# A change to a kernel

A Trainium2 kernel in Tile. Each change is traced through the code before it is run; then its result is given, and at the end why.

## The inputs

From the reference program:

~~~python
kernel_name = 'mk_flamingo_gated_d1_seqx_r4_0f3247'
~~~

The reference program's inputs, by name, type and shape:

~~~text
x: float32 [16, 112, 256]
ctx_768: float32 [16, 375, 192]
mask_BxS2_bf1: bool [16, 375]
g_xattn: float32 [1]
g_ffn: float32 [1]
L0_xattn_Wq: float32 [256, 256]
L0_xattn_Wk: float32 [192, 256]
L0_xattn_Wv: float32 [192, 256]
L0_xattn_Wo: float32 [256, 256]
L0_ffn_router_w: float32 [8, 256]
L0_ffn_gate_w: float32 [8, 256, 512]
L0_ffn_gate_b: float32 [8, 512]
L0_ffn_up_w: float32 [8, 256, 512]
L0_ffn_up_b: float32 [8, 512]
L0_ffn_down_w: float32 [8, 512, 256]
L0_ffn_down_b: float32 [8, 256]
~~~

## The kernel

This version passes the check below. Parts that the changes do not touch are left out, as marked.

~~~python
from contextlib import ExitStack
import concourse.bass as bass
import concourse.tile as tile
from concourse import mybir
from concourse.masks import make_identity
from concourse._compat import with_exitstack
F32 = mybir.dt.float32
I32 = mybir.dt.int32
AF = mybir.ActivationFunctionType
ALU = mybir.AluOpType
AX = mybir.AxisListType
PSUM = bass.MemoryType.PSUM
def merge(*lists):
    order = [
        ((i + 0.5) / len(steps), n, i) for n, steps in enumerate(lists) for i in range(len(steps))
    ]
    for _, n, i in sorted(order):
        lists[n][i]()
@with_exitstack
def kernel_body(
    ctx: ExitStack,
    tc: tile.TileContext,
# ... lines 23 to 39 left out
):
    nc = tc.nc
    B, N, D = x.shape
    C, M = ctxT.shape[1], ctxT.shape[2]
    H, HD = 16, 16
    E, _, F = gate_w.shape
    KD = D // 128
    CW = C - 128
    NG = H // 4
    R_MAX, R_MASK = HD, HD + 1
    KC = 125
    NKC = M // KC
    NF = F // 128
    T = B * N
    TOP = 2
    BLK = 128
    CAP = T
    NBLK = TOP * T // BLK + E - 1
    BMAX = CAP // BLK
    FIRST = B - 5
    NA = -(-(TOP * FIRST * N - E * (BLK - 1)) // BLK)
    NB = NBLK - NA
    MAIN = NB - 3
    WB = 2 * F + D
    EPS = 1e-5
    BIG = 1e30
    PE, SP = mybir.EngineType.PE, mybir.EngineType.SP
    DVE, ACT = mybir.EngineType.DVE, mybir.EngineType.Activation
    POOL = mybir.EngineType.Pool
    const = ctx.enter_context(tc.tile_pool(name="const", bufs=1))
    small = ctx.enter_context(tc.tile_pool(name="small", bufs=2))
    wpool = ctx.enter_context(tc.tile_pool(name="w", bufs=1))
    dram = ctx.enter_context(tc.tile_pool(name="dram", bufs=1, space=bass.MemoryType.DRAM))
    normed = dram.tile([T, D], F32, name="normed", tag="normed")
    routed = dram.tile([E * CAP, 2], F32, name="routed", tag="routed")
    out_rows = out.rearrange("b n d -> (b n) d")
    bias_d = dram.tile([E, WB], F32, name="bias_d", tag="bias_d")
    wg = wpool.tile([128, E, KD, F], F32, name="wg", tag="wg")
    wu = wpool.tile([128, E, KD, F], F32, name="wu", tag="wu")
    wd = wpool.tile([128, E, NF, D], F32, name="wd", tag="wd")
    def load_w(e):
        return [
            lambda: nc.scalar.dma_start(
                out=wg[:, e], in_=gate_w[e].rearrange("(k p) f -> p k f", p=128)
            ),
            lambda: nc.scalar.dma_start(
                out=wu[:, e], in_=up_w[e].rearrange("(k p) f -> p k f", p=128)
            ),
            lambda: nc.scalar.dma_start(
                out=wd[:, e], in_=down_w[e].rearrange("(k p) d -> p k d", p=128)
            ),
        ]
    ident = const.tile([128, 128], F32)
    make_identity(nc, ident)
    mhalf = const.tile([128, 1], F32)
    nc.gpsimd.memset(mhalf, -0.5)
    tiny = const.tile([128, 1], F32)
    nc.gpsimd.memset(tiny, 1e-9)
    rwT = const.tile([128, KD, E], F32)
    ones = const.tile([128, 128], F32)
    nc.gpsimd.memset(ones, 1.0)
    ahead = const.tile([N, N], F32)
# ... lines 102 to 105 left out
    region = const.tile([128, E], F32)
    for e in range(E):
        nc.gpsimd.memset(region[:, e : e + 1], float(e * CAP))
    number_i = const.tile([N, B], I32)
    nc.gpsimd.iota(number_i, pattern=[[N, B]], base=0, channel_multiplier=1)
    number = const.tile([N, B], F32)
    nc.gpsimd.tensor_copy(number, number_i)
    lane_i = const.tile([128, 1], I32)
    nc.gpsimd.iota(lane_i, pattern=[[0, 1]], base=0, channel_multiplier=1)
    lane = const.tile([128, 1], F32)
    nc.gpsimd.tensor_copy(lane, lane_i)
    index_i = const.tile([128, NBLK], I32)
    nc.gpsimd.iota(index_i, pattern=[[1, NBLK]], base=0, channel_multiplier=0)
    index = const.tile([128, NBLK], F32)
    nc.gpsimd.tensor_copy(index, index_i)
    upto = const.tile([128, E, E], F32)
# ... lines 122 to 125 left out
    clear = const.tile([128, D], F32)
    nc.gpsimd.memset(clear, 0.0)
    counts = [const.tile([N, E], F32, name=f"counts{i}") for i in range(2)]
    nc.gpsimd.memset(counts[0], 0.0)
    with tc.tile_pool(name="lconst", bufs=1) as lc, tc.tile_pool(
        name="l2", bufs=2
    ) as l2, tc.tile_pool(name="pt", bufs=3) as ptp, tc.tile_pool(
        name="ps_s", bufs=2, space=PSUM
    ) as ps_s, tc.tile_pool(name="ps_m", bufs=3, space=PSUM) as ps_m, tc.tile_pool(
        name="ps_o", bufs=1, space=PSUM
    ) as ps_o, tc.manual_schedule(engines={PE, SP, DVE, ACT}), ExitStack() as room:
        ac = room.enter_context(tc.tile_pool(name="aconst", bufs=1))
        a2 = room.enter_context(tc.tile_pool(name="a2", bufs=2))
        early = ExitStack()
        early.enter_context(tc.manual_schedule(engines={POOL}))
        ctx_tiles, xas, xss = {}, {}, {}
        def load_wide(tile, rows, part, q=nc.sync):
            if part == 0:
                q.dma_start(out=tile[:, 0, :], in_=rows[:128])
            else:
                for i in range(2):
                    q.dma_start(out=tile[i * CW : (i + 1) * CW, 1, :], in_=rows[128:])
        def load_ctx(b, q=nc.sync):
            ctx_tiles[b] = a2.tile([128, 2, M], F32, name=f"c_{b}", tag="c", bufs=3)
            for part in range(2 if b else 0):
                load_wide(ctx_tiles[b], ctxT[b], part, q)
        def load_xa(b, q=nc.sync):
            xas[b] = a2.tile([N, D], F32, name=f"xa_{b}", tag="xa", bufs=3)
            q.dma_start(out=xas[b], in_=x[b])
        def load_xs(b):
            xss[b] = l2.tile([N, D], F32, name=f"xs_{b}", tag="xs", bufs=3)
            nc.sync.dma_start(out=xss[b], in_=x[b])
        mu = ac.tile([B, M], mybir.dt.uint8)
# ... lines 159 to 161 left out
        wk_sb = ac.tile([128, 2, D], F32)
# ... lines 163 to 166 left out
        wq_sb = ac.tile([128, KD, D], F32)
        nc.scalar.dma_start(out=wq_sb, in_=wq.rearrange("(k p) d -> p k d", p=128))
        load_wide(wk_sb, wk, 1, nc.scalar)
        table = ac.tile([128, 1], F32)
# ... lines 171 to 173 left out
        wv_sb = ac.tile([128, 2, D], F32)
        for part in range(2):
            load_wide(wv_sb, wv, part, nc.scalar)
        gates = const.tile([128, 2], F32)
        wo_sb = lc.tile([128, KD, D], F32)
        stage_b = ac.tile([128, 2, E * NF], F32, name="stage_b")
        def load_more():
            nc.sync.dma_start(out=gates[:, 0:1], in_=g_xattn.partition_broadcast(128))
            nc.sync.dma_start(out=gates[:, 1:2], in_=g_ffn.partition_broadcast(128))
            nc.sync.dma_start(out=wo_sb, in_=wo.rearrange("(k p) d -> p k d", p=128))
            nc.sync.dma_start(out=rwT, in_=routerT.rearrange("(k p) e -> p k e", p=128))
            nc.sync.dma_start(out=stage_b[:, 0, :], in_=gate_bT)
            nc.sync.dma_start(out=stage_b[:, 1, :], in_=up_bT)
            nc.sync.dma_start(out=bias_d[:, 2 * F :], in_=down_b)
            nc.sync.dma_start(
                out=routed.rearrange("(p r) w -> p (r w)", p=128),
                in_=clear[:, : E * CAP * 2 // 128],
            )
        id4 = ident.rearrange("p (r d) -> p r d", d=32)
        row_max = ac.tile([128, 1], F32)
        nc.vector.reduce_sum(row_max, id4[:, :, R_MAX], axis=AX.X)
        k_sb = [
            (lc if i == (B - 1) % 3 else ac).tile([128, NG, M], F32, name=f"k{i}")
            for i in range(3)
        ]
        v_sb = [
            (lc if i == (B - 1) % 2 else ac).tile([KC, NKC, H // 2, 3, HD], F32, name=f"v{i}")
            for i in range(2)
        ]
        q_sb = [ac.tile([128, NG, 2 * N], F32, name=f"q{i}") for i in range(2)]
        mt = ac.tile([N, NG, 4, 32], F32)
        def set_keys(i, copy):
            copy(
                k_sb[i].rearrange("p g m -> p (g m)"), row_max.to_broadcast([128, NG * M])
            )
        def set_queries(i):
            nc.gpsimd.tensor_copy(
                q_sb[i].rearrange("p g n -> p (g n)"), row_mask.to_broadcast([128, NG * 2 * N])
            )
        set_keys(0, nc.vector.tensor_copy)
        row_mask = ac.tile([128, 1], F32)
        nc.vector.reduce_sum(row_mask, id4[:, :, R_MASK], axis=AX.X)
        wqp = [ptp.tile([128, H, 32], F32, name=f"wqp{k}", tag="pt") for k in range(KD)]
        for k in range(KD):
            nc.gpsimd.memset(wqp[k], 0.0)
        scrap = lc.tile([1, 1], F32)
        iota_e = lc.tile([N, E], F32)
        valid = ac.tile([B, 1], F32)
        nc.vector.reduce_max(valid, mu, axis=AX.X)
        valid_b = ac.tile([B, 128], F32)
        nc.vector.tensor_copy(valid_b, valid.to_broadcast([B, 128]))
        low = ac.tile([B, 1], F32)
        nc.vector.tensor_scalar(low, valid, BIG, None, ALU.mult)
        warm = ps_m.tile([128, 512], F32, name="warm", tag="m")
        for _ in range(8):
            nc.tensor.matmul(warm[:, :128], lhsT=ident, rhs=ident, start=True, stop=True)
        vps = ps_m.tile([128, 512], F32, name="vps", tag="m")
        nc.tensor.transpose(vps[:, :B], valid_b, ident[:B, :B])
        q_scale = ac.tile([128, B], F32)
        mb = ac.tile([B, M], F32)
        tg = const.tile([128, 2], F32)
        def bias_rows():
            for i in range(2):
                bps = ps_m.tile([128, 512], F32, name=f"bps{i}", tag="m")
                nc.tensor.transpose(bps[: E * NF, :128], stage_b[:, i, :], ident)
                bsb = small.tile([E * NF, 128], F32, name=f"bsb{i}", tag=f"bsb{i}", bufs=1)
                nc.scalar.copy(bsb, bps[: E * NF, :128])
                nc.sync.dma_start(
                    out=bias_d[:, i * F : (i + 1) * F].rearrange("e (k p) -> e k p", p=128),
                    in_=bsb,
                )
        st = [{} for _ in range(B)]
        pairs = [{} for _ in range(B // 2)]
        def apart(ins, b, what):
            if b >= FIRST:
                tc.declare_no_dep(ins.ins, group=what + "_first", reason="rows of others")
                tc.add_to_no_dep_group(what + "_late", ins.ins)
        def first(ins, j, what):
            if j < NA:
                tc.declare_no_dep(ins.ins, group=what + "_late", reason="rows of others")
                tc.add_to_no_dep_group(what + "_first", ins.ins)
        def ln_stats(s, src):
            stats = small.tile([N, nc.vector.BN_STATS_DIM], F32, name="stats", tag="stats")
            nc.vector.bn_stats(stats, src)
            s["mv"] = small.tile([N, nc.vector.BN_AGGR_DIM], F32, name="mv", tag="mv", bufs=4)
            nc.vector.bn_aggr(s["mv"], stats)
            ve = small.tile([N, 1], F32, name="ve", tag="ve")
            nc.vector.tensor_scalar_add(ve, s["mv"][:, 1:2], EPS)
            s["rstd"] = small.tile([N, 1], F32, name="rstd", tag="rstd", bufs=4)
            nc.gpsimd.tensor_tensor(s["rstd"], ve, mhalf[:N], ALU.pow)
        def ln_apply(s, src, dst):
            nc.vector.tensor_scalar(
                dst, src, s["mv"][:, 0:1], s["rstd"], ALU.subtract, ALU.mult
            )
        def norm_a(b):
            ln_stats(st[b], xas[b])
        def norm_b(b):
            st[b]["xn"] = a2.tile([N, D], F32, name=f"xn_{b}", tag="xn")
            ln_apply(st[b], xas[b], st[b]["xn"])
        def turn_x(b):
            pr = pairs[b // 2]
            if b % 2 == 0:
                pr["xnT"] = a2.tile([128, KD, 2, N], F32, name=f"xnT_{b}", tag="xnT")
            ps = ps_m.tile([128, 512], F32, name=f"xt_{b}", tag="m")
# ... lines 278 to 289 left out
        def queries(b):
            pr, u = pairs[b // 2], b % 2
            ps = ps_m.tile([128, 512], F32, name=f"q_{b}", tag="m")
# ... lines 293 to 300 left out
            if u == 0:
                pr["qc"] = a2.tile([128, 2, 2 * N], F32, name=f"qc_{b}", tag="qc", bufs=1)
            nc.vector.tensor_copy(pr["qc"][:, u], ps[:, : 2 * N])
        def first_queries(u):
            q1 = pairs[0]["q1"] = q_sb[0]
            ps = ps_m.tile([128, 512], F32, name=f"fq_{u}", tag="m")
# ... lines 307 to 323 left out
        def spread_queries(b):
            if b % 2 == 0:
                return
            qc = pairs[b // 2]["qc"]
            q1 = pairs[b // 2]["q1"] = q_sb[b // 2 % 2]
            for r in range(4):
                for gh in range(2):
                    nc.sync.dma_start(
                        out=q1[32 * r : 32 * r + HD, gh : NG : 2, :],
                        in_=qc[64 * gh + 16 * r : 64 * gh + 16 * r + HD],
                    )
        def masks(b):
            for r in range(4):
                row = 32 * r + R_MASK
                nc.sync.dma_start(
                    out=k_sb[b % 3][row : row + 1],
                    in_=mb[b : b + 1].unsqueeze(1).to_broadcast([1, NG, M]),
                )
        def keys(b, j):
            c = ctx_tiles[b]
            if j == 0:
                st[b]["kc"] = a2.tile([128, 2, M], F32, name=f"kc_{b}", tag="kc", bufs=2)
            ps = st[b]["kp", j] = ps_m.tile([128, 512], F32, name=f"kp_{b}_{j}", tag="m")
            nc.tensor.matmul(
                ps[:, :M], lhsT=wk_sb[:, 0, j * 128 : (j + 1) * 128], rhs=c[:, 0, :],
                start=True, stop=False,
            )
        def keys_end(b):
            c = ctx_tiles[b]
            for j in range(2):
                rows = slice(j * CW, (j + 1) * CW)
                nc.tensor.matmul(
                    st[b]["kp", j][:, :M],
                    lhsT=wk_sb[rows, 1, j * 128 : (j + 1) * 128],
                    rhs=c[rows, 1, :],
                    start=False, stop=True,
                )
            for j in range(2):
                keys_out(b, j)
        def keys_out(b, j):
            ps = st[b]["kp", j]
            nc.scalar.copy(st[b]["kc"][:, j, :], ps[:, :M])
            if j == 1:
                spread_keys(b, 0)
                if b > 0:
                    spread_keys(b, 1)
        def spread_keys(b, gh, q=nc.sync):
            kt, kc = k_sb[b % 3], st[b]["kc"]
            for r in range(4):
                q.dma_start(
                    out=kt[32 * r : 32 * r + HD, gh : NG : 2, :],
                    in_=kc[64 * gh + 16 * r : 64 * gh + 16 * r + HD],
                )
        def values(b, chunks):
            ct = ctx_tiles[b]
            pss = []
            for c in chunks:
                ps = ps_m.tile([128, 512], F32, name=f"vp_{b}_{c}", tag="m")
# ... lines 382 to 385 left out
                )
            for i, (c, ps) in enumerate(zip(chunks, pss)):
                rows = slice(i * CW, (i + 1) * CW)
                nc.tensor.matmul(
# ... lines 390 to 399 left out
        def maxima(b, u):
            g, rp = divmod(u, 2)
            q1, kt = pairs[b // 2]["q1"], k_sb[b % 3]
            ps = ps_s.tile([128, 2, 512], F32, name=f"s_{b}_{u}", tag="s")
            def head(j):
                rows = slice(32 * (2 * rp + j), 32 * (2 * rp + j) + 32)
                nc.tensor.matmul(
                    ps[:N, j, :M],
                    lhsT=q1[rows, g, (b % 2) * N : (b % 2 + 1) * N],
                    rhs=kt[rows, g, :],
                    start=True,
                    stop=True,
                )
            def empty():
                nc.vector.reduce_max(
                    mt[:, g, 2 * rp : 2 * rp + 2, R_MAX], ps[:N, :, :M], axis=AX.X
                )
            return [lambda j=j: head(j) for j in range(2)], empty
        def q_less_max(b):
            ps = ps_m.tile([128, 512], F32, name=f"mt_{b}", tag="m")
# ... lines 420 to 425 left out
            st[b]["q2"] = l2.tile([128, NG, N], F32, name=f"q2_{b}", tag="q2")
# ... lines 427 to 432 left out
        def scores(b, u):
            c, rp = divmod(u, 2)
            q2, kt = st[b]["q2"], k_sb[b % 3]
            ps = ps_s.tile([128, 2, 512], F32, name=f"st_{b}_{u}", tag="s")
            def group(g):
                for j in range(2):
                    rows = slice(32 * (2 * rp + j), 32 * (2 * rp + j) + 32)
                    nc.tensor.matmul(
                        ps[:KC, j, g * N : (g + 1) * N],
                        lhsT=kt[rows, g, c * KC : (c + 1) * KC],
                        rhs=q2[rows, g, :],
                        start=True,
                        stop=True,
                    )
            def empty():
                pt = st[b][u] = ptp.tile([KC, 2, NG * N], F32, name=f"pt_{b}_{u}", tag="pt")
                nc.scalar.activation(pt, ps[:KC, :, : NG * N], AF.Exp)
            return [lambda g=g: group(g) for g in range(NG)], empty
        def both(i, first, second):
            units = [
                what(i + shift, u) for what, shift, u in (first, second) if 0 <= i + shift < B
            ]
            merge(*(steps for steps, _ in units))
            for _, empty in units:
                empty()
        def weighted(b, c):
            if c == 0:
                st[b]["o"] = ps_o.tile([128, 512], F32, name=f"o_{b}", tag="o")
# ... lines 461 to 472 left out
            if c == NKC - 1:
                st[b]["osb"] = l2.tile([128, NG * N], F32, name=f"osb_{b}", tag="osb", bufs=1)
                nc.scalar.copy(st[b]["osb"], o[:, : NG * N])
        def turn_o(b):
            s = st[b]
            ps = ps_m.tile([128, 512], F32, name=f"ot_{b}", tag="m")
# ... lines 479 to 483 left out
            rd = small.tile([N, H // 2, 2], F32, name="rd", tag="rd")
            nc.vector.reciprocal(rd, o4[:, :, 1:3, 0])
            s["on"] = l2.tile([N, H // 2, 2, HD], F32, name=f"on_{b}", tag="on", bufs=1)
# ... lines 487 to 492 left out
        def turn_on(b):
            s = st[b]
            ps = ps_m.tile([128, 512], F32, name=f"ont_{b}", tag="m")
            on = s["on"].rearrange("p h t d -> p (h t d)")
            for k in range(KD):
                nc.tensor.transpose(
                    ps[:, k * N : (k + 1) * N], on[:, k * 128 : (k + 1) * 128], ident[:N, :N]
                )
            s["onT"] = l2.tile([128, KD * N], F32, name=f"onT_{b}", tag="onT", bufs=1)
            nc.scalar.copy(s["onT"], ps[:, : KD * N])
        def project(b):
            s, xb = st[b], xss[b]
            ps = ps_m.tile([128, 512], F32, name=f"pr_{b}", tag="m")
# ... lines 506 to 518 left out
        def norm2(b):
            s = st[b]
            s["row"] = l2.tile([N, D], F32, name=f"row_{b}", tag="row")
            ln_apply(s, xss[b], s["row"])
            nc.sync.dma_start(out=normed[b * N : (b + 1) * N], in_=s["row"])
            s["ent"] = small.tile([N, TOP, 2], F32, name=f"ent_{b}", tag="ent", bufs=3)
            nc.gpsimd.tensor_copy(
                s["ent"][:, :, 0], number[:, b : b + 1].to_broadcast([N, TOP])
            )
        def turn_x2(b):
            s = st[b]
            ps = ps_m.tile([128, 512], F32, name=f"x2t_{b}", tag="m")
            for k in range(KD):
                nc.tensor.transpose(
                    ps[:, k * N : (k + 1) * N],
                    s["row"][:, k * 128 : (k + 1) * 128],
                    ident[:N, :N],
                )
            s["x2"] = l2.tile([128, KD * N], F32, name=f"x2_{b}", tag="x2", bufs=1)
            nc.scalar.copy(s["x2"], ps[:, : KD * N])
        def logits(b):
            s = st[b]
            lp = ps_m.tile([128, 512], F32, name=f"lg_{b}", tag="m")
# ... lines 542 to 546 left out
            mx = small.tile([N, 1], F32, name="mx", tag="mx")
            nc.vector.reduce_max(mx, lp[:N, :E], axis=AX.X)
            ex = small.tile([N, E], F32, name="ex", tag="ex")
            nc.vector.tensor_scalar(ex, lp[:N, :E], mx, None, ALU.subtract)
            s["exp_in"] = ex
        def logits_exp(b):
            s = st[b]
            s["ex"] = small.tile([N, E], F32, name="exx", tag="exx")
            nc.scalar.activation(s["ex"], s["exp_in"], AF.Exp)
        def choose(b):
            s = st[b]
            sm = small.tile([N, 1], F32, name="sm", tag="sm")
            nc.vector.reduce_sum(sm, s["ex"], axis=AX.X)
            nc.vector.reciprocal(sm, sm)
            pr = small.tile([N, E], F32, name="pr", tag="pr")
            nc.vector.tensor_scalar(pr, s["ex"], sm, None, ALU.mult)
            top = small.tile([N, 8], F32, name="top", tag="top")
            nc.vector.max(top, pr)
            which = small.tile([N, 8], mybir.dt.uint32, name="which", tag="which")
            nc.vector.max_index(which, top, pr)
            tot = small.tile([N, 1], F32, name="tot", tag="tot")
# ... lines 568 to 574 left out
            own = small.tile([N, TOP], F32, name="own", tag="own")
            nc.vector.tensor_copy(own, which[:, 0:TOP])
            s["ch"] = small.tile([N, TOP, E], F32, name="ch", tag="ch")
# ... lines 578 to 583 left out
            s["sel"] = small.tile([N, E], F32, name="sel", tag="sel")
            nc.vector.tensor_tensor(s["sel"], s["ch"][:, 0], s["ch"][:, 1], ALU.add)
        def place(b):
            s = st[b]
            pos = ps_m.tile([128, 512], F32, name=f"pos_{b}", tag="m")
# ... lines 589 to 593 left out
            at = small.tile([N, E], F32, name="at", tag="at")
            nc.vector.tensor_tensor(at, pos[:N, :E], region[:N], ALU.add)
            both = small.tile([N, TOP, E], F32, name="both", tag="both")
# ... lines 597 to 599 left out
            picked = small.tile([N, TOP], F32, name="picked", tag="picked")
            nc.vector.reduce_sum(picked, both, axis=AX.X)
            slot = small.tile([N, TOP], I32, name="slot", tag="slot")
# ... lines 603 to 633 left out
        def tm(t, m):
            return both, (scores, -1, t), (maxima, 0, m)
# ... lines 636 to 700 left out
        def row_counts():
            ps = ps_m.tile([128, 512], F32, name="cps", tag="m")
            nc.tensor.matmul(
                ps[:, :E], lhsT=ones[:N, :], rhs=counts[plan["n"] % 2], start=True, stop=True
            )
            return ps[:, :E]
        def sums_of(rows, factor, out, name):
            sums = lc.tile([128, E, E], F32, name=name)
            nc.vector.scalar_tensor_tensor(
                sums, upto, factor, rows.unsqueeze(1).to_broadcast([128, E, E]),
                ALU.mult, ALU.mult,
            )
            nc.vector.reduce_sum(out, sums, axis=AX.X)
        def whole_blocks(nb, count, most, name):
            more = lc.tile([128, E, most], F32, name=name)
            full = [128, E, most]
            nc.vector.scalar_tensor_tensor(
                more,
                index[:, 1 : most + 1].unsqueeze(1).to_broadcast(full),
                float(BLK),
                count.unsqueeze(2).to_broadcast(full),
                ALU.mult,
                ALU.is_le,
            )
            nc.vector.reduce_sum(nb, more, axis=AX.X)
        first_a = lc.tile([128, NA], I32)
        expert_a = lc.tile([128, NA], I32)
        base_a = lc.tile([128, E], F32)
        taken = lc.tile([128, E], F32)
        behind = lc.tile([128, E], F32)
        nb_a = lc.tile([128, E], F32)
        end_a = lc.tile([128, E], F32)
        begin_a = lc.tile([128, E], F32)
        past_a = lc.tile([128, NA, E], F32)
        own_a = lc.tile([128, NA, E], F32)
        at_a = lc.tile([128, NA], F32)
# ... lines 737 to 739 left out
            def rows():
                plan["n"] = FIRST
                pa["count"] = row_counts()
# ... lines 743 to 772 left out
        def plan_taken():
            nc.vector.tensor_scalar(behind, begin_a, float(NA), None, ALU.min)
            nc.vector.scalar_tensor_tensor(
                taken, end_a, float(NA), behind, ALU.min, ALU.subtract
            )
            nc.vector.scalar_tensor_tensor(
                behind, taken, float(BLK), region, ALU.mult, ALU.add
            )
        bs = [{} for _ in range(NBLK)]
        ents = lc.tile([BLK, NBLK, 2], F32, name="ents")
        toks = lc.tile([BLK, NBLK], I32, name="toks")
        LEAD = 4
        columns = {"a": (first_a, expert_a)}
        def of_block(j):
            return ("a", j) if j < NA else ("b", j - NA)
        def load_list(j):
            which, n = of_block(j)
            at = nc.values_load(
                columns[which][0][0:1, n : n + 1],
                engines=[SP], min_val=0, max_val=E * CAP - BLK,
            )
            first(
                nc.sync.dma_start(out=ents[:, j, :], in_=routed[bass.ds(at, BLK), :]), j, "lists"
            )
        def tokens(j, n):
            nc.vector.tensor_copy(toks[:, j : j + n], ents[:, j : j + n, 0])
        def gather(j):
            bs[j]["x"] = ptp.tile([BLK, D], F32, name=f"x_{j}", tag="x", bufs=LEAD + 1)
            nc.gpsimd.indirect_dma_start(
                out=bs[j]["x"],
                out_offset=None,
                in_=normed[: FIRST * N] if j < NA else normed,
                in_offset=bass.IndirectOffsetOnAxis(toks[:, j : j + 1], 0),
            )
# ... lines 807 to 839 left out
        rp = room.enter_context(tc.tile_pool(name="rows", bufs=3))
        hp = room.enter_context(tc.tile_pool(name="h", bufs=2))
        room.enter_context(tc.manual_schedule(engines={POOL}))
        def load_bias(j):
            which, n = of_block(j)
            ex = nc.values_load(
                columns[which][1][0:1, n : n + 1], engines=[SP], min_val=0, max_val=E - 1
            )
            bs[j]["b"] = rp.tile([BLK, WB], F32, name=f"b_{j}", tag="b", bufs=4)
            nc.sync.dma_start(
                out=bs[j]["b"],
                in_=bias_d[bass.ds(ex, 1)].partition_broadcast(BLK).rearrange("p o w -> p (o w)"),
            )
        FULL, LAST = NA + E, NA + MAIN
        pp = room.enter_context(tc.tile_pool(name="plan", bufs=1))
        E2 = 2 * E
        def column(name, n=1, d=None, dtype=F32):
            return pp.tile([128, n] if d is None else [128, n, d], dtype, name=name)
# ... lines 858 to 869 left out
        tos = pp.tile([BLK, E], I32, name="tos")
        row_i, row_n = column("row_i", BLK, dtype=I32), column("row_n", BLK)
        nc.gpsimd.iota(row_i, pattern=[[1, BLK]], base=0, channel_multiplier=0)
        V = nc.vector
        def by_column(t):
            return t.unsqueeze(1).to_broadcast([128, NB, E2])
        def by_part(t):
            return t.unsqueeze(2).to_broadcast([128, NB, E2])
        def plan_lanes():
            V.tensor_copy(row_n, row_i)
            V.tensor_scalar(sizes[:, E:], region, 0.0, float(BLK), ALU.mult, ALU.add)
        def plan_rest():
            def rows():
                plan["n"] = B
                V.tensor_copy(count, row_counts())
            def experts():
                parts = [128, NB, 2, E]
                V.tensor_tensor(
                    work.rearrange("p n (h e) -> p n h e", e=E),
                    own.rearrange("p n (h e) -> p n h e", e=E),
                    index[:, :E].unsqueeze(1).unsqueeze(1).to_broadcast(parts),
                    ALU.mult,
                )
            return [
                rows,
                lambda: whole_blocks(whole_n, count, BMAX, "more_b"),
                lambda: V.tensor_tensor(sized[:, E:], whole_n, taken, ALU.subtract),
                lambda: V.scalar_tensor_tensor(
                    rest, whole_n, -float(BLK), count, ALU.mult, ALU.add
                ),
                lambda: V.tensor_scalar(sized[:, :E], rest, 0.0, None, ALU.is_gt),
                lambda: sums_of(sized[:, :E], 1.0, ends[:, :E], "sums_r"),
                lambda: sums_of(sized[:, E:], 1.0, ends[:, E:], "sums_w"),
                lambda: V.tensor_scalar(
                    ends[:, E:], ends[:, E:], ends[:, E - 1 : E], None, ALU.add
                ),
                lambda: V.tensor_tensor(begins, ends, sized, ALU.subtract),
                lambda: V.tensor_scalar(over, ends[:, E2 - 1 :], -float(MAIN), None, ALU.add),
                lambda: V.tensor_tensor(own, by_column(begins), by_part(where), ALU.is_le),
                lambda: V.tensor_tensor(work, by_column(ends), by_part(where), ALU.is_le),
                lambda: V.tensor_tensor(own, own, work, ALU.subtract),
                lambda: V.scalar_tensor_tensor(
                    bases[:, :E], whole_n, float(BLK), region, ALU.mult, ALU.add
                ),
                lambda: V.tensor_copy(bases[:, E:], behind),
                lambda: V.scalar_tensor_tensor(
                    bases, begins, -float(BLK), bases, ALU.mult, ALU.add
                ),
                lambda: V.scalar_tensor_tensor(
                    work, by_part(where), float(BLK), by_column(bases), ALU.mult, ALU.add
                ),
                lambda: V.tensor_tensor(work, work, own, ALU.mult),
                lambda: V.reduce_sum(at, work, axis=AX.X),
                lambda: V.tensor_copy(first_b, at),
                experts,
                lambda: V.reduce_sum(expert, work, axis=AX.X),
                lambda: V.tensor_copy(expert_b, expert),
                lambda: V.tensor_tensor(work, own, by_column(sizes), ALU.mult),
                lambda: V.reduce_sum(left, work, axis=AX.X),
                lambda: V.tensor_scalar(here, left, lane, None, ALU.is_gt),
                lambda: V.tensor_scalar(over_i, over, 0.0, None, ALU.max),
            ]
        pending = []
        def targets(j, n):
            m = slice(j - NA, j - NA + n)
            V.tensor_tensor(ents[:, j : j + n, 1], ents[:, j : j + n, 1], here[:, m], ALU.mult)
            if j < FULL:
                u = hp.tile([BLK, 2], F32, name=f"u_{j}", tag="u")
                V.scalar_tensor_tensor(
                    u, ents[:, j : j + n, 0], lane, left[:, m], ALU.subtract, ALU.add
                )
                behind_it = [
                    hp.tile([BLK, BLK], F32, name=f"bi_{j}_{i}", tag="bi", bufs=4)
                    for i in range(n)
                ]
                for i, t in enumerate(behind_it):
                    V.tensor_scalar(t, row_n, u[:, i : i + 1], None, ALU.is_ge)
                pending.append((j, n, behind_it))
        def aim():
            for j, n, behind_it in pending:
                m = slice(j - NA, j - NA + n)
                ps = ps_o.tile([128, 512], F32, name=f"ai_{j}", tag="o")
                for i, t in enumerate(behind_it):
                    nc.tensor.matmul(
                        ps[:, i * E : (i + 1) * E], lhsT=t, rhs=here[:, :E], start=True, stop=True
                    )
                other = hp.tile([BLK, 2], F32, name=f"ot_{j}", tag="ot")
                for i in range(n):
                    k = j - NA + i
                    V.scalar_tensor_tensor(
                        other[:, i : i + 1], ps[:, i * E + k : i * E + k + 1], lane, left[:, k : k + 1],
                        ALU.add, ALU.subtract,
                    )
                own_t = hp.tile([BLK, 2], F32, name=f"ow_{j}", tag="ow")
                V.tensor_tensor(own_t, ents[:, j : j + n, 0], other, ALU.subtract)
                V.tensor_tensor(own_t, own_t, here[:, m], ALU.mult)
                V.tensor_tensor(tos[:, m], own_t, other, ALU.add)
            pending.clear()
        def turn(j):
            s = bs[j]
            ps = ps_m.tile([128, 512], F32, name=f"bx_{j}", tag="m")
            for k in range(KD):
                nc.tensor.transpose(
                    ps[:, k * BLK : (k + 1) * BLK], s["x"][:, k * 128 : (k + 1) * 128], ident
                )
            s["xT"] = rp.tile([128, KD, BLK], F32, name=f"xT_{j}", tag="xT")
            nc.scalar.copy(s["xT"].rearrange("p k n -> p (k n)"), ps[:, : KD * BLK])
        def gate(j):
            s = bs[j]
            which, n = of_block(j)
            s["e"] = nc.values_load(
                columns[which][1][0:1, n : n + 1], engines=[PE], min_val=0, max_val=E - 1
            )
            s["ps"] = ps_s.tile([128, 2, 512], F32, name=f"gu_{j}", tag="s")
            product(j, 0, wg)
        def product(j, i, w):
            s = bs[j]
            for k in range(KD):
                nc.tensor.matmul(
                    s["ps"][:, i, :F],
                    lhsT=s["xT"][:, k, :],
                    rhs=w[:, bass.ds(s["e"], 1), k, :].rearrange("p o f -> p (o f)"),
                    start=(k == 0),
                    stop=(k == KD - 1),
                )
        def up(j):
            product(j, 1, wu)
            gated(j)
            upped(j)
        def with_bias(j, i):
            s = bs[j]
            nc.vector.tensor_tensor(
                s["gu"][:, i], s["ps"][:, i, :F], s["b"][:, i * F : (i + 1) * F], ALU.add
            )
        def gated(j):
            s = bs[j]
            s["gu"] = hp.tile([BLK, 2, F], F32, name=f"gu_{j}", tag="gu")
            with_bias(j, 0)
            s["sg"] = hp.tile([BLK, F], F32, name=f"sg_{j}", tag="sg")
            nc.scalar.activation(s["sg"], s["gu"][:, 0], AF.Tanh, scale=0.5)
        def upped(j):
            s = bs[j]
            with_bias(j, 1)
            gu, sg = s["gu"], s["sg"]
            nc.vector.scalar_tensor_tensor(sg, sg, 1.0, gu[:, 0], ALU.add, ALU.mult)
            s["h"] = hp.tile([BLK, F], F32, name=f"h_{j}", tag="h")
            nc.vector.tensor_tensor(s["h"], sg, gu[:, 1], ALU.mult)
            s["pb"] = hp.tile([BLK, D], F32, name=f"pb_{j}", tag="pb", bufs=3)
            nc.scalar.activation(
                s["pb"], s["b"][:, 2 * F :], AF.Copy, scale=ents[:, j, 1:2]
            )
        def turn_h(j):
            s = bs[j]
            ps = ps_m.tile([128, 512], F32, name=f"ht_{j}", tag="m")
            for f in range(NF):
                nc.tensor.transpose(
                    ps[:, f * BLK : (f + 1) * BLK], s["h"][:, f * 128 : (f + 1) * 128], ident
                )
            s["hT"] = hp.tile([128, NF, BLK], F32, name=f"hT_{j}", tag="hT")
            nc.scalar.activation(
                s["hT"].rearrange("p k n -> p (k n)"), ps[:, : NF * BLK], AF.Copy, scale=0.5
            )
        def down(j):
            s = bs[j]
            pd = ps_m.tile([128, 512], F32, name=f"pd_{j}", tag="m")
            for f in range(NF):
                nc.tensor.matmul(
                    pd[:, :D],
                    lhsT=s["hT"][:, f, :],
                    rhs=wd[:, bass.ds(s["e"], 1), f, :].rearrange("p o d -> p (o d)"),
                    start=(f == 0),
                    stop=(f == NF - 1),
                )
            y = hp.tile([BLK, D], F32, name=f"y_{j}", tag="y", bufs=6)
            nc.vector.scalar_tensor_tensor(
                y, pd[:, :D], ents[:, j, 1:2], s["pb"], ALU.mult, ALU.add
            )
            dest = out_rows[: FIRST * N] if j < NA else out_rows
            to = tos[:, j - NA : j - NA + 1] if NA <= j < FULL else toks[:, j : j + 1]
            nc.gpsimd.indirect_dma_start(
                out=dest,
                out_offset=bass.IndirectOffsetOnAxis(to, 0),
                in_=y,
                in_offset=None,
                compute_op=ALU.add,
            )
        listed = [0]
        def others(j):
            aim()
            if 0 <= j + 4 < LAST:
                load_bias(j + 4)
            for _ in range(2):
                if 0 < listed[0] < min(LAST, j + LEAD + 6):
                    load_list(listed[0])
                    listed[0] += 1
            ahead_j = j + LEAD
            if NA + 4 <= ahead_j < LAST and (ahead_j - NA) % 2 == 0:
                tokens(ahead_j, min(2, LAST - ahead_j))
                targets(ahead_j, min(2, LAST - ahead_j))
            if LEAD <= ahead_j < NA or NA + 4 <= ahead_j < LAST:
                gather(ahead_j)
            if j > 0:
                down(j - 1)
        pieces = [lambda: turn(0)]
        for j in range(LAST - 1):
            def begin(j=j):
                gate(j)
                turn(j + 1)
                if j > 0:
                    turn_h(j - 1)
            pieces += [begin, lambda j=j: up(j), lambda j=j: others(j)]
        def ending():
            j = LAST - 1
            gate(j)
            gated(j)
            turn_h(j - 1)
            product(j, 1, wu)
            upped(j)
            down(j - 1)
            turn_h(j)
            down(j)
        pieces.append(ending)
        def blocks(n):
            for _ in range(n):
                pieces.pop(0)()
        def exps(u):
            for step in (unit := scores(B - 1, u))[0]:
                step()
            unit[1]()
        for j in range(4):
            load_bias(j)
        fetch(B)
        plan_lanes()
        choose(B - 4)
        blocks(1)
        exps(0)
        turn_o(B - 2)
        turn_x2(B - 3)
        blocks(1)
        exps(1)
        place(B - 4)
        blocks(1)
        turn_on(B - 2)
        exps(2)
        weighted(B - 1, 0)
        logits(B - 3)
        blocks(1)
        logits_exp(B - 3)
        exps(3)
        project(B - 2)
        blocks(1)
        exps(4)
        norm2(B - 2)
        weighted(B - 1, 1)
        blocks(1)
        choose(B - 3)
        exps(5)
        blocks(1)
        turn_x2(B - 2)
        blocks(1)
        weighted(B - 1, 2)
        place(B - 3)
        blocks(1)
        turn_o(B - 1)
        blocks(1)
        logits(B - 2)
        blocks(1)
        logits_exp(B - 2)
        turn_on(B - 1)
        blocks(2)
        choose(B - 2)
        project(B - 1)
        blocks(2)
        norm2(B - 1)
        place(B - 2)
        blocks(2)
        turn_x2(B - 1)
        blocks(2)
        logits(B - 1)
        blocks(1)
        logits_exp(B - 1)
        blocks(1)
        choose(B - 1)
        blocks(2)
        place(B - 1)
        plan_taken()
        blocks(1)
        steps = plan_rest()
        for n in (7, 7, 6):
            for _ in range(n):
                steps.pop(0)()
            if n == 6:
                for j in range(4):
                    load_list(NA + j)
                listed[0] = NA + 4
            blocks(1)
        for i, step in enumerate(steps):
            if i == 4:
                tokens(NA, 2)
                gather(NA)
                gather(NA + 1)
            step()
        blocks(2)
        targets(NA, 2)
        blocks(1)
        tokens(NA + 2, 2)
        targets(NA + 2, 2)
        gather(NA + 2)
        gather(NA + 3)
        while pieces:
            blocks(1)
        def more(k):
            j = LAST + k
            with tc.If(over_n > k):
                load_list(j)
                load_bias(j)
                tokens(j, 1)
                gather(j)
                turn(j)
                gate(j)
                up(j)
                turn_h(j)
                down(j)
                if j + 1 < NBLK:
                    more(k + 1)
        over_n = nc.values_load(over_i[0:1, 0:1], min_val=0, max_val=NB - MAIN)
        more(0)
def kernel(**inputs):
    import numpy as np
    import concourse.bacc as bacc
    from concourse.bass_utils import run_bass_kernel_spmd
    def bias_rows(a):
        e, f = a.shape
        return a.reshape(e * f // 128, 128).T
    a = {k: np.asarray(v) for k, v in inputs.items()}
    given = {
        "x": a["x"],
        "ctxT": a["ctx_768"].transpose(0, 2, 1),
        "mask": a["mask_BxS2_bf1"].view(np.uint8),
        "g_xattn": a["g_xattn"],
        "g_ffn": a["g_ffn"],
        "wq": a["L0_xattn_Wq"],
        "wk": a["L0_xattn_Wk"],
        "wv": a["L0_xattn_Wv"],
        "wo": a["L0_xattn_Wo"],
        "routerT": a["L0_ffn_router_w"].T,
        "gate_w": a["L0_ffn_gate_w"],
        "gate_bT": bias_rows(a["L0_ffn_gate_b"]),
        "up_w": a["L0_ffn_up_w"],
        "up_bT": bias_rows(a["L0_ffn_up_b"]),
        "down_w": a["L0_ffn_down_w"],
        "down_b": a["L0_ffn_down_b"],
    }
    nc = bacc.Bacc("TRN2", target_bir_lowering=False, num_devices=1)
    arrays, args = {}, []
    for name, v in given.items():
        v = np.ascontiguousarray(v)
        arrays[f"in_{name}_dram"] = v
        args.append(
            nc.dram_tensor(
                f"in_{name}_dram", v.shape, mybir.dt.from_np(v.dtype), kind="ExternalInput"
            ).ap()
        )
    args.append(nc.dram_tensor("out_dram", a["x"].shape, F32, kind="ExternalOutput").ap())
    with tile.TileContext(nc) as tc:
        kernel_body(tc, *args)
    r = run_bass_kernel_spmd(nc, [arrays], core_ids=[0])
    return r.results[0]["out_dram"]
~~~

## The check

Each version is built for the chip and then run in the instruction-level simulator with its race detector on. The run must end, and the outputs must be finite and agree with the reference within bounds. A version can fail by a data race, a semaphore race, a deadlock, NaN or inf, wrong values, a read of memory that it has not written, or a refusal by the build. The simulator fills memory that was never written with NaN and refuses most reads of bytes that still belong to an earlier tile. Tile gives a tile its slot at its first write; tiles of one tag take their slots in the order in which the code first writes them, while other ready work may be reordered; a deadlock over slots is found when the kernel is built. The race detector takes semaphore waits and drains, with what follows from them, as order. Queue order serves between TensorE's matmuls and transposes, except in the row-tile case below; on another engine it does not order a compute instruction's write after an earlier compute instruction's read, whatever the distance. It also counts as data races, when nothing orders them, two engines on one PSUM bank and 32-partition quadrant, reads included; two matmuls from different row tiles of one tiling mode into one bank and quadrant; and two Pool instructions in which different Q7 cores both read or both write the same 16 partitions, the cores being counted from each operand's start partition. A wait on an engine's compute instruction covers its earlier compute instructions. Most reads of SBUF or PSUM bytes last written under another tensor's name are refused, padding included.

## Change 1, to the kernel above

~~~diff
--- before.py
+++ after.py
@@ -1155,21 +1155,21 @@
         plan_taken()
         blocks(1)
         steps = plan_rest()
-        for n in (7, 7, 6):
+        for part, (n, then) in enumerate([(7, 1), (7, 2), (6, 0), (3, 1)]):
             for _ in range(n):
                 steps.pop(0)()
-            if n == 6:
+            if part == 2:
                 for j in range(4):
                     load_list(NA + j)
                 listed[0] = NA + 4
-            blocks(1)
+            blocks(then)
         for i, step in enumerate(steps):
-            if i == 4:
+            if i == 2:
                 tokens(NA, 2)
                 gather(NA)
                 gather(NA + 1)
             step()
-        blocks(2)
+        blocks(1)
         targets(NA, 2)
         blocks(1)
         tokens(NA + 2, 2)
~~~

### Trace

1. Hunks in order.
   - Loop header: `[(7, 1), (7, 2), (6, 0), (3, 1)]` replaces `(7, 7, 6)` with one piece after each. It touches how many `steps` are popped and where `pieces` run.
   - `if part == 2` replaces `if n == 6`. It places `load_list(NA..NA+3)` and `listed[0] = NA + 4`.
   - `blocks(then)` replaces `blocks(1)`.
   - `if i == 2` replaces `if i == 4`. It places `tokens(NA, 2)` and two gathers (`toks`, tag `x`).
   - `blocks(1)` replaces `blocks(2)` before `targets(NA, 2)`.
   - No shape, tag or operand changes.

2. Count of `plan_rest`: rows 1, whole_blocks 2, sized 3, rest 4, sized 5, sums 6 and 7, ends 8, begins 9, over 10, own 11, work 12, own 13, bases 14 to 16, work 17 and 18, at 19, first_b 20, experts 21, expert 22, expert_b 23, work 24, left 25, here 26, over_i 27. Before, 20 were popped and 7 remained. Now 23 are popped and 4 remain, so no pop hits an empty list. Their relative order is unchanged, so every `work`, `own` and `bases` rewrite keeps its order on VectorE.

3. Count of pieces. Up to `plan_taken()` and its `blocks(1)`, the calls sum to 24. Piece 1 is `turn(0)`; piece n has j = (n-2)//3. Piece 24 is `up(7)`, 25 `others(7)`, 26 `begin(8)`, 27 `up(8)`, 28 `others(8)`, 29 `begin(9)`, 30 `up(9)`. Old: 1+1+1+2+1 = 6. New: 1+2+0+1+1+1 = 6. Both reach piece 30 before `tokens(NA + 2, 2)`.

4. New order: steps 1-7, `others(7)`, steps 8-14, `begin(8)`, `up(8)`, steps 15-20, four lists, steps 21-23, `others(8)`, steps 24-25, tokens and gathers of NA and NA+1, steps 26-27, `begin(9)`, `targets(NA, 2)`, `up(9)`, then tokens, targets and gathers of NA+2.

5. Are the lists read from an unwritten `first_b`? `load_list(NA + j)` does `values_load(columns[which][0]...)`; step 20 `V.tensor_copy(first_b, at)` is the last of part 2, ahead of the lists. Closed. The line that sets `columns["b"]` is not printed; its place is not moved by the diff.

6. Does some `load_bias` read `expert_b` early? `others(7)` loads bias 11 and `others(8)` loads bias 12. Old: `expert_b` was written after piece 27 and before piece 28. New: step 23 also lies between 27 and 28. The set of bias loads ahead of the write is the same. Since the old version would have read an unwritten column otherwise, bias 11 must be an "a" block, which gives NA >= 12.

7. Does the later `listed[0]` skip lists? The guard `0 < listed[0]` matters only in an `others` piece. Setting it after 27 rather than 26 moves it past `up(8)` only, which has no list load. The first user is `others(8)` in both. Every later list therefore loads at the same piece.

8. The gathers now follow `others(8)`. For NA = 12, `others(8)` gathers nothing, because 12 < NA is false and NA+4 = 16. Tag `x` has 5 slots; `turn(9)` ran in piece 26, so x_10 and x_11 are live, then x_12, x_13, and after `turn(10)` also x_14, x_15: live 11 to 15, five. For NA above 12, `gather(12)` comes first, then NA and NA+1: also five live. With NA = 14 the order is 12, 14, 15, 16, 17, 13. x_17 waits for `turn(11)` and x_13 for `turn(12)`; the x tiles of both are gathered earlier on Pool, so no cycle starts there. `turn(NA)` is in `begin(NA-1)`, at or after `begin(11)`, past the gathers.

9. Can VectorE stop in `tokens(NA, 2)`? It waits for list DMAs issued on SP before `load_bias(12)` in `others(8)`. b_12 takes the slot of b_8 (4 bufs), last read by `s["pb"]` in `up(8)`, piece 27, issued earlier. The lists need `first_b` and the last scatter of `place(B - 1)`, both earlier. No wait points forward.

10. Pool now issues the `down(7)` scatter before the two gathers. The scatter needs y_7, written on VectorE in `others(8)`, ahead of `tokens(NA, 2)`. Scatter writes `out`, gathers read `normed`; the tensors differ. Scatter order stays 7, 8, and so on, and the `y` tag order (6 slots) is the same.

11. `targets(NA, 2)` reads `here` and `left` (steps 26, 25) and `ents` of NA, NA+1. All are written before it. `pending` is still empty at `others(8)`, since targets come after piece 29, and `aim` first works at `others(9)` as before. `tos` precedes `down(NA)`. `tokens` reads column 0, `targets` rewrites column 1, after it.

12. PSUM: `row_counts()` takes one `m` bank in step 1 and step 1 reads it at once; no piece moved across it. The shift of `up(8)` ahead of steps 15-20 only reorders SBUF plan work with `product`, `gated` and `upped`, whose `gu_8` bank pair was taken in `begin(8)`. Tag `m` order (turns, `ht`, `pd`) is unchanged.

13. Names: `part` and `then` are rebound in the kernel function. The printed later closures use their own `j`, `n`, `i`; `load_wide` takes `part` as a parameter. `over_i` is written at step 27, ahead of the final `values_load`.

14. Weighing: the change permutes independent work and keeps each producer ahead of its consumer. The riskiest moved access is `gather(NA)` after `others(8)`, closed by `turn(NA)` lying in `begin(NA-1)` with NA >= 12 and by the slot count of tag `x`. The forecast is a pass.

Verdict before the run: it passes the check (chance of passing: 95 in 100).

### Result

The version passed the check. It also gave the right result on a Trainium2 chip.

## Why change 1 passed

A near version read memory that it had not written, or went out of bounds:

~~~text
RuntimeError: Attempt to read data for sbuf tensor expert_b_4919 (id: 677) accessed memory that's potentially conflicting with
  - xnT_12_2660 (line 276, id: 401)
~~~

From that version to this one:

~~~diff
--- before.py
+++ after.py
@@ -1156,8 +1156,8 @@
         blocks(1)
         steps = plan_rest()
-        for n, then in (7, 1), (7, 2), (6, 1):
+        for part, (n, then) in enumerate([(7, 1), (7, 2), (6, 0), (3, 1)]):
             for _ in range(n):
                 steps.pop(0)()
-            if n == 6:
+            if part == 2:
                 for j in range(4):
                     load_list(NA + j)
@@ -1165,5 +1165,5 @@
             blocks(then)
         for i, step in enumerate(steps):
-            if i == 4:
+            if i == 2:
                 tokens(NA, 2)
                 gather(NA)
~~~

The weakest place is `load_bias(12)`, issued by `others(8)` through `load_bias(j + 4)`. It reads `expert_b` by `nc.values_load(columns[which][1][0:1, n : n + 1], engines=[SP], ...)` if block 12 is a "b" block. `expert_b` is first written by step 23 of 27, `V.tensor_copy(expert_b, expert)`. Of the pieces, 24 have run before `steps`; piece 28 is `others(8)`.

The near version ran (7, 1), (7, 2), (6, 1): pieces 25, 26 and 27, then steps 15 to 20, then piece 28. The bias load therefore came three steps before the write. The message names that read: `expert_b_4919` conflicting with `xnT_12_2660`, bytes still belonging to an earlier tile. So block 12 is a "b" block, NA <= 12. `others(7)` loads bias 11 before the write in both versions and this one passes, so NA >= 12; NA is 12, and the read is column 0 of `expert_b`.

`(6, 0), (3, 1)` holds piece 28 back until steps 21 to 23 have run. Tile orders a read after the writes already traced; it cannot wait for one traced later. The rule on foreign bytes is the checker's, and the producer order comes from the code. The version also gave the right result on the chip.

The trace in hindsight. Step 6 decided it: it places the write of `expert_b` between pieces 27 and 28 and notes that `others(8)` loads bias 12. The recount agrees: 27 steps, 24 pieces before them, and piece 30 reached by both versions. Step 6 infers NA >= 12 from the earlier version having passed; the near run adds NA <= 12, so the cases of NA above 12 in step 8 do not arise. Step 14 names `gather(NA)` as the riskiest moved access, while the near run shows that the narrow margin was the bias load. Step 5 rests on left-out lines for how `columns["b"]` is set; the pass settles that doubt for the simulator.

To carry over. When calls that run queued pieces are moved among the steps of a plan, number both lists and check that each piece reading a plan column through `values_load` is traced after the step that first writes that column.
